# A change to a kernel

A Trainium2 kernel in raw Bass. Each change is traced through the code before it is run; then its result is given, and at the end why.

## The inputs

From the reference program:

~~~python
kernel_name = 'mk_adj_ffn_d2_adj_r2_fc4cd4'
~~~

The reference program's inputs, by name, type and shape:

~~~text
x: float32 [8, 1024, 128]
adj: float32 [8, 1024, 1024]
L0_gnn_W_w: float32 [128, 128]
L0_gnn_W_b: float32 [128]
L0_gnn_A: float32 [128, 128]
L0_gnn_gate_w: float32 [1, 256]
L0_gnn_gate_b: float32 [1]
L0_ffn_gamma: float32 [128]
L0_ffn_beta: float32 [128]
L0_ffn_Wr: float32 [128, 8]
L0_ffn_br: float32 [8]
L0_ffn_W1: float32 [8, 128, 256]
L0_ffn_b1: float32 [8, 256]
L0_ffn_W2: float32 [8, 256, 128]
L0_ffn_b2: float32 [8, 128]
L1_gnn_W: float32 [128, 128]
L1_gnn_b: float32 [128]
L1_gnn_alpha: float32 []
L1_ffn_Wr: float32 [128, 8]
L1_ffn_br: float32 [8]
L1_ffn_ln_g: float32 [8, 128]
L1_ffn_ln_b: float32 [8, 128]
L1_ffn_W1: float32 [8, 128, 512]
L1_ffn_b1: float32 [8, 512]
L1_ffn_W2: float32 [8, 512, 128]
L1_ffn_b2: float32 [8, 128]
~~~

## The kernel

This version passes the check below. Parts that the changes do not touch are left out, as marked.

~~~python
import concourse.bass as bass
from concourse import mybir
from contextlib import ExitStack
import numpy as np
P = 128
D = 128
NB = 8
T = 8
NODES = P * T
NTOK = NB * NODES
E = 8
TOPK = 2
HID = (256, 512)
CH = tuple(h // P for h in HID)
EPS = 1e-5
BIG = 3.0e38
TILE = 256
HALVES = TILE // P
NTILES = -(-((NTOK * TOPK + E * (TILE - 1)) // TILE) // 4) * 4
REGION = NTOK + TILE
SPARE = E * REGION
ZROWS = SPARE + (NTILES - NTOK * TOPK // TILE) * TILE
ROW = D + 2
NSPARE = (ZROWS - SPARE) // TILE
PADS = E + NSPARE
YROWS = NTOK * TOPK + PADS * TILE
WSCALE = 64.0
_WIDTHS = [
# ... lines 29 to 38 left out
NPARAM = _at
GROUPS = ((0, 3), (3, 6), (6, 8))
LN_STAT = ((T + 6, T + 8), (T + 6, T + 7))
LN_RATE = tuple(tuple(a + 4 for a in s) for s in LN_STAT)
LN_ALL = (LN_RATE[0], (LN_RATE[1][0], LN_RATE[1][1] + 2))
Y_ADDED = 2
CMB_GROUP, CMB_USED, CMB_ALL = (3, 1), (9, 3), (9 + 2 + T, 3)
R1_LOGITS, R1_GAP, R1_ALL = 1, (9, 10), (14, 15)
R2_BASE, R2_ALL = 6, 10
ZL_ALL = 4
NPREP = 9
def moe_gnn(nc, x, adj, params, w1_0, w2_0, w1_1, w2_1, out):
    f32, f16, i32, u32 = mybir.dt.float32, mybir.dt.float16, mybir.dt.int32, mybir.dt.uint32
    ALU, ACT, AX = mybir.AluOpType, mybir.ActivationFunctionType, mybir.AxisListType
    ds = bass.ds
    ctx = ExitStack()
    with ctx:
        def sb(name, shape, dt=f32):
            return ctx.enter_context(nc.sbuf_tensor(name, shape, dt))
        def sem(name):
            return ctx.enter_context(nc.semaphore(name))
        zq = [nc.dram_tensor(f"zq{l}", [ZROWS, ROW], f32).ap() for l in range(2)]
        yq = [nc.dram_tensor(f"yq{l}", [YROWS, D], f32).ap() for l in range(2)]
        xs = [nc.dram_tensor(f"xs{l}", [NTOK, D], f32).ap() for l in range(2)]
# ... lines 63 to 67 left out
        col = lambda name: par[:, COL[name][0]:COL[name][1]]
# ... lines 69 to 74 left out
        ident16 = sb("ident16", [P, P], f16)
# ... lines 76 to 79 left out
        xin = [sb(f"xin{i}", [P, T, D]) for i in range(2)]
# ... lines 81 to 86 left out
        dif = sb("dif", [P, T, D])
        x3 = [sb(f"x3_{i}", [P, T, D]) for i in range(2)]
# ... lines 89 to 105 left out
        M = sb("M", [P, T + 1, E], f16)
        pos, pp = sb("pos", [P, T, E]), sb("pp", [P, TOPK, T, E])
        alias = lambda buf, a, b: buf[:, :, :].rearrange("p a b -> p (a b)")[:, a:b]
        yflat = yin[:, :, :, :].rearrange("p a b c -> p (a b c)")
        zr = [yflat[:, i * HALVES * ROW:(i + 1) * HALVES * ROW].rearrange("p (s f) -> p s f", s=HALVES) for i in range(4)]
        ye = [alias(xin[0], i * HALVES * D, (i + 1) * HALVES * D).rearrange("p (s f) -> p s f", s=HALVES) for i in range(4)]
        wst = [alias(z, 0, 1024).rearrange("p (k n) -> p k n", k=2), zT[:, :].rearrange("p (k n) -> p k n", k=2)]
        padflat = alias(adjs[1], 0, PADS * HALVES * ROW)
        padrow = padflat.rearrange("p (k s f) -> p k s f", k=PADS, s=HALVES)
        ylast = [yin[:, :, :, :],
                 adjs[0][:, 0:2, :].rearrange("p a b -> p (a b)").rearrange("p (t k d) -> p t k d", t=T, k=TOPK)]
        h32 = [alias(n1[i], 0, 1024) for i in range(2)]
        h16 = [alias(dif, 0, 1024).bitcast(f16).rearrange("p (k n) -> p k n", k=2),
               alias(z, 0, 1024).bitcast(f16).rearrange("p (k n) -> p k n", k=2)]
        zTe = [hT[:, 256 * i:256 * i + 256].bitcast(f16) for i in range(2)]
        yT = [hT[:, 512 + 256 * i:768 + 256 * i] for i in range(2)]
        le = alias(n1[0], 0, NTILES * E).rearrange("p (i e) -> p i e", e=E)
# ... lines 123 to 125 left out
        ti = hT[:, 512:512 + 4 * NTILES].rearrange("p (k i) -> p k i", i=NTILES)
        bank = [ctx.enter_context(nc.psum_tensor(f"bank{i}", [P, 512], f32)) for i in range(8)]
        acc, trb, hb, pb = bank[0:2], bank[2:4], bank[4:6], bank[6:8]
        zt_ps = trb[0][:, 0:256].bitcast(f16)
        hid_ps = [[bank[0], bank[1]], [bank[4], bank[5]]]
        yT_ps, y_ps = pb[0], pb[1]
        s_par, s_prep, s_prepT, s_tab, s_tabc = (
            sem(n) for n in ("s_par", "s_prep", "s_prepT", "s_tab", "s_tabc"))
        class Layer:
            def __init__(self, l):
# ... lines 136 to 149 left out
                self.spare, self.pad_built = s("spare"), s("pad_built")
                self.w_in, self.w_hi, self.w_lo = [s("w_in0"), s("w_in1")], s("w_hi"), s("w_lo")
                self.b1_ps, self.b1_done = s("b1_ps"), s("b1_done")
                self.zr_in, self.y_st = [s(f"zr_in{i}") for i in range(4)], [s(f"y_st{i}") for i in range(4)]
                self.zt_ready, self.zt_done, self.hps, self.gelu = s("zt_ready"), s("zt_done"), s("hps"), s("gelu")
                self.hhi, self.h16 = s("hhi"), s("h16")
                self.yT_ps, self.yT_done, self.y_ps, self.y_done = s("yT_ps"), s("yT_done"), s("y_ps"), s("y_done")
        LY = [Layer(0), Layer(1)]
        f_in, f_sum, f_out = [sem("f_in0"), sem("f_in1")], sem("f_sum"), [sem("f_out0"), sem("f_out1")]
        f_add, s_tick = sem("f_add"), sem("s_tick")
        class Steps:
            def __init__(self, eng, s, per_call):
                self.eng, self.s, self.per = eng, s, per_call
            def begin(self, call):
                self.first, self.k = call * self.per, 0
            def put(self, ins):
                ins.then_inc(self.s, 1)
                self.k += 1
            def sync(self):
                self.eng.wait_ge(self.s, self.first + self.k)
            def link(self, ins):
                self.put(ins)
                self.sync()
            def end(self):
                assert self.k == self.per, (self.k, self.per)
        def batches(eng, step):
            step(0, 0, 0, 0)
            step(1, 0, 1, 1)
            with eng.Fori(1, NB // 2 - 1) as u:
                step(2 * u, u, 0, 2)
                step(2 * u + 1, u, 1, 3)
            step(NB - 2, NB // 2 - 1, 0, NB - 2)
            step(NB - 1, NB // 2 - 1, 1, NB - 1)
        def tiles(eng, step):
            for j in range(4):
                step(j, 0, j, j)
            with eng.Fori(1, NTILES // 4 - 1) as u:
                for j in range(4):
                    step(4 * u + j, u, j, 4 + j)
            for j in range(4):
                step(NTILES - 4 + j, NTILES // 4 - 1, j, NTILES - 4 + j)
        block = ctx.enter_context(nc.Block())
        @block.sync
        def _(sp):
            sp.dma_start(par[:, :], params).then_inc(s_par, 16)
            def load_x(l, b, u, j, least):
                y = LY[l]
                if least >= 2:
                    sp.wait_ge(y.cmb, CMB_ALL[l] * (b - 2) + CMB_USED[l])
                src = x_v if l == 0 else xs_v[0]
                sp.dma_start(xin[j][:, :, :], src[ds(b * P, P), :, :]).then_inc(y.x_in[j], 16)
                if l == 1:
                    if least >= 1:
                        sp.wait_ge(y.ln[0], LN_ALL[0][1] * (b - 1) + Y_ADDED)
                    sp.dma_start(yin[:, :, :, :], yq_v[0][ds(b * P, P), :, :, :]).then_inc(y.x_in[j], 16)
            def load_adj(l, b, u, j, least):
                y = LY[l]
                if least >= 2:
                    sp.wait_ge(y.acc_ready, 2 * b - 2)
                elif l == 1:
                    sp.wait_ge(LY[0].acc_ready, 2 * NB)
                for c in range(4):
                    sp.dma_start(adjs[j][:, 2 * c:2 * c + 2, :],
                                 adj[ds(b * T + 2 * c, 2), :, :].rearrange("t p i -> p t i")).then_inc(y.adj_in[j][c], 16)
            def store_x3(l, b, u, j, least):
                sp.wait_ge(LY[l].cmb, CMB_ALL[l] * (b + 1))
                sp.dma_start(xs_v[l][ds(b * P, P), :, :], x3[j][:, :, :]).then_inc(LY[l].x3_stored[j], 16)
            def graph(l):
                if l == 1:
                    for s in LY[0].y_st:
                        sp.wait_ge(s, 32 * (NTILES // 4))
                    for s in LY[0].x3_stored:
                        sp.wait_ge(s, 16 * (NB // 2))
                for b in range(2):
                    load_x(l, b, 0, b, b)
                    if l == 0:
                        load_adj(l, b, 0, b, b)
                def step(b, u, j, least):
                    if least < NB - 2:
                        load_adj(l, b + 2, u + 1, j, least + 2)
                        load_x(l, b + 2, u + 1, j, least + 2)
                    store_x3(l, b, u, j, least)
                batches(sp, step)
            def experts(l):
                y = LY[l]
                sp.wait_ge(s_tab, 3 * (l + 1))
                sp.wait_ge(y.pad_built, 2)
                for e in range(E):
                    first = sp.value_load(padtab[0:1, e:e + 1], min_val=e * REGION, max_val=e * REGION + NTOK)
                    sp.dma_start(zq[l][ds(first, TILE), :].rearrange("(s p) f -> p s f", p=P),
                                 padrow[:, e, :, :]).then_inc(y.pads, 16)
                for k in range(NSPARE):
                    sp.dma_start(zq[l][SPARE + k * TILE:SPARE + (k + 1) * TILE, :].rearrange("(s p) f -> p s f", p=P),
                                 padrow[:, E + k, :, :]).then_inc(y.spare, 16)
                sp.wait_ge(y.pads, 16 * E)
                for s in y.scat:
                    sp.wait_ge(s, 16 * TOPK * T * (NB // 2))
                def step(i, u, j, least):
                    row = sp.value_load(tab[0:1, 1, ds(i, 1)], min_val=0, max_val=ZROWS - TILE)
                    if least >= 4:
                        sp.wait_ge(y.y_st[j], 32 * u)
                    sp.dma_start(zr[j][:, :, :], zq[l][ds(row, TILE), :].rearrange("(s p) f -> p s f", p=P))\
                        .then_inc(y.zr_in[j], 16)
                    if l == 0 and least in (2, 3):
                        if least == 3:
                            sp.wait_ge(y.spare, 16 * NSPARE)
                        load_adj(1, least - 2, 0, least - 2, least - 2)
                for j in range(4):
                    step(j, 0, j, j)
                with sp.Fori(1, NTILES // 4 - 2) as u:
                    for j in range(4):
                        step(4 * u + j, u, j, 4 + j)
                sp.wait_ge(y.spare, 16 * NSPARE)
                for i in range(NTILES - NSPARE, NTILES):
                    step(i, i // 4, i % 4, i)
            graph(0)
            experts(0)
            graph(1)
            experts(1)
            for s in LY[1].y_st:
                sp.wait_ge(s, 32 * (NTILES // 4))
            for s in LY[1].x3_stored:
                sp.wait_ge(s, 16 * (NB // 2))
            def load_last(b, j):
                sp.dma_start(xin[j][:, :, :], xs_v[1][b * P:(b + 1) * P, :, :]).then_inc(f_in[j], 16)
                sp.dma_start(ylast[j], yq_v[1][b * P:(b + 1) * P, :, :, :]).then_inc(f_in[j], 16)
            load_last(0, 0)
            load_last(1, 1)
            for b in range(NB):
                j = b % 2
                sp.wait_ge(f_sum, b + 1)
                sp.dma_start(out_v[b * P:(b + 1) * P, :, :], xin[j][:, :, :]).then_inc(f_out[j], 16)
                if b + 2 < NB:
                    sp.wait_ge(f_out[j], 16 * (b // 2 + 1))
# ... lines 284 to 287 left out
        def _(act):
            def seeds(y, i, call, n, least):
                act.wait_ge(y.ln[i], LN_ALL[i][y.l] * call + LN_STAT[i][y.l])
                act.activation(ln_l[i][:, 0:n, :], ln_v[i][:, 0:n, :], ACT.Ln).then_inc(y.seed[i], 1)
                act.wait_ge(y.seed[i], 2 * call + 1)
                act.activation(ln_y[i][:, 0:n, :], ln_l[i][:, 0:n, :], ACT.Exp, scale=-0.5).then_inc(y.seed[i], 1)
            def normalise(y, i, call, dst, src):
                act.wait_ge(y.ln[i], LN_ALL[i][y.l] * call + LN_RATE[i][y.l])
                for t in range(T):
                    ins = act.activation(dst[:, t, :], src[:, t, :], ACT.Identity,
                                         bias=ln_m[i][:, t:t + 1], scale=ln_r[i][:, 0, t:t + 1])
                ins.then_inc(y.norm[i], 1)
            def ln1(l, n, j, least):
                y = LY[l]
                seeds(y, 0, n, 1, least)
                if least >= 2:
                    act.wait_ge(y.cmb, CMB_ALL[l] * (n - 2) + CMB_USED[l])
                normalise(y, 0, n, n1[j], xin[j])
            def t1_evac(l, n, least, hf):
                y = LY[l]
                if least >= 1 and hf == 0:
                    act.wait_ge(y.h_ready, 3 * n)
                act.wait_ge(y.t1_ready, 2 * n + hf + 1)
                act.activation(n1T[:, 512 * hf:512 * hf + 512], trb[hf][:, :], ACT.Copy).then_inc(y.t1_done, 1)
            def t2_evac(l, n, least, hf):
                y = LY[l]
                if least >= 1 and hf == 0:
                    act.wait_ge(y.lg_ready, n)
                act.wait_ge(y.t2_ready, 2 * n + hf + 1)
                act.activation(zT[:, 512 * hf:512 * hf + 512], trb[hf][:, :], ACT.Copy).then_inc(y.t2_done, 1)
            def acc_evac(l, b, least, hf):
                y = LY[l]
                act.wait_ge(y.acc_ready, 2 * b + hf + 1)
                if not (least == 0 and hf == 0):
                    act.wait_ge(y.hT_ready, 2 * b + hf)
                if l == 0:
                    act.activation(hpc[:, 0, :], acc[hf][:, :], ACT.Copy).then_inc(y.acc_done, 1)
                else:
                    act.activation(hpc[:, 0, :], acc[hf][:, :], ACT.Relu)
                    act.activation(hpc[:, 1, :], acc[hf][:, :], ACT.Relu, scale=-1.0).then_inc(y.acc_done, 1)
            def routing_exp(l, n):
                y = LY[l]
                act.wait_ge(y.r1, R1_ALL[l] * n + R1_GAP[l])
                act.activation(rt_e[:, :], rt_d[:, :], ACT.Exp).then_inc(y.rt_e, 1)
            def load_weights(l, e):
                j = e % 2
                act.dma_start(wst[j][:, 0, 0:HID[l]], w1_d[l][e]).then_inc(LY[l].w_in[j], 16)
                act.dma_start(wst[j][:, 1, 0:HID[l]], w2_d[l][e]).then_inc(LY[l].w_in[j], 16)
            def graph(l):
                y = LY[l]
                ln1(l, 0, 0, 0)
                ln1(l, 1, 1, 1)
                for hf in range(2):
                    t1_evac(l, 0, 0, hf)
                load_weights(l, 0)
                load_weights(l, 1)
                for e in range(E):
                    j = e % 2
                    act.wait_ge(y.w_in[j], 32 * (e // 2 + 1))
                    act.activation(w1q[l][:, e, 0, :], wst[j][:, 0, 0:HID[l]], ACT.Copy,
                                   scale=g64[:, l, e:e + 1]).then_inc(y.w_hi, 1)
                    act.activation(w2q[l][:, e, 0, :], wst[j][:, 1, 0:HID[l]], ACT.Copy,
                                   scale=WSCALE).then_inc(y.w_hi, 1)
                    if e + 2 < E:
                        act.wait_ge(y.w_hi, 2 * (e + 1))
                        act.wait_ge(y.w_lo, 2 * (e + 1))
                        act.wait_ge(y.b1_ps, e + 1)
                        load_weights(l, e + 2)
                def step(b, u, j, least):
                    acc_evac(l, b, least, 0)
                    if least < NB - 1:
                        for hf in range(2):
                            t1_evac(l, b + 1, least + 1, hf)
                    acc_evac(l, b, least, 1)
                    if least >= 1:
                        for hf in range(2):
                            t2_evac(l, b - 1, least - 1, hf)
                        routing_exp(l, b - 1)
                    if l == 0:
                        act.wait_ge(y.cmb, CMB_ALL[0] * b + CMB_USED[0])
                        act.activation(ge[:, :], gl[:, :], ACT.Exp, scale=-1.0).then_inc(y.gate_e, 1)
                    seeds(y, 1, b, 1 + l, least)
                    normalise(y, 1, b, z, x3[j])
                    act.wait_ge(y.norm[1], b + 1)
                    if least >= 2:
                        act.wait_ge(y.scat[j], 16 * TOPK * T * u)
                    act.activation(zrow16[j][:, :, 0, 0:D], z[:, :, :], ACT.Copy).then_inc(y.zhi, 1)
                    if least < NB - 2:
                        ln1(l, b + 2, j, least + 2)
                batches(act, step)
                for hf in range(2):
                    t2_evac(l, NB - 1, NB - 1, hf)
                routing_exp(l, NB - 1)
            def experts(l):
                y = LY[l]
                act.wait_ge(s_tab, 3 * (l + 1))
                def expert(i):
                    return act.value_load(tab[0:1, 0, ds(i, 1)], min_val=0, max_val=E - 1)
                def gelu(i, least):
                    e = expert(i)
                    k = least % 2
                    if least >= 2:
                        act.wait_ge(y.h16, i - 1)
                    for c in range(CH[l]):
                        if c % 2 == 0:
                            act.wait_ge(y.hps, CH[l] // 2 * i + c // 2 + 1)
                        ins = act.activation(h32[k][:, 256 * c:256 * c + 256],
                                             hid_ps[k][c // 2][:, 256 * (c % 2):256 * (c % 2) + 256], ACT.Gelu,
                                             bias=b1tab[l][:, ds(e * CH[l] + c, 1)], scale=1.0 / WSCALE)
                        if c % 2 == 1:
                            ins.then_inc(y.gelu, 1)
                def yt(i, least):
                    e = expert(i)
                    k = least % 2
                    act.wait_ge(y.yT_ps, i + 1)
                    if least >= 2:
                        act.wait_ge(y.y_ps, i - 1)
                    act.activation(yT[k], yT_ps[:, 0:TILE], ACT.Identity,
                                   bias=col(f"b2_{l}")[:, ds(e, 1)], scale=1.0 / WSCALE).then_inc(y.yT_done, 1)
                def step(i, u, j, least):
                    gelu(i, least)
                    if least >= 1:
                        yt(i - 1, least - 1)
                tiles(act, step)
                yt(NTILES - 1, NTILES - 1)
            act.wait_ge(s_par, 16)
            act.wait_ge(s_prep, NPREP)
            for l in range(2):
# ... lines 416 to 418 left out
        def _(pe):
            ident = col("ident_gate")[:, 0:P]
            def t1(l, n, least):
                y, j = LY[l], least % 2
                pe.wait_ge(y.norm[0], n + 1)
                for hf in range(2):
                    if least >= 1:
                        pe.wait_ge(y.t1_done, 2 * n - 1 + hf)
                    if least >= 3:
                        pe.wait_ge(y.t2_done, 2 * (n - 3) + hf + 1)
                    for t in range(4):
                        ins = pe.transpose(trb[hf][:, t * P:t * P + P], n1[j][:, 4 * hf + t, :], ident)
                    ins.then_inc(y.t1_ready, 1)
            def h_rows(l, n, least):
                y = LY[l]
                w = col(f"wt{l}")
                for g, (a, b) in enumerate(GROUPS):
                    pe.wait_ge(y.t1_done, 2 * n + (1 if g == 0 else 2))
                    if least >= 1 or g == 2:
                        pe.wait_ge(y.h_done, 3 * n + (g == 2))
# ... lines 439 to 508 left out
            def graph(l):
                y = LY[l]
                t1(l, 0, 0)
                h_rows(l, 0, 0)
                for e in range(E):
                    pe.wait_ge(y.w_in[e % 2], 32 * (e // 2 + 1))
                    beta = col("beta") if l == 0 else col("lnb")[:, e:e + 1]
                    for c in range(CH[l]):
                        k = e * CH[l] + c
                        ins = pe.matmul(pb[1][:, k:k + 1], wst[e % 2][:, 0, c * P:c * P + P], beta, start=True, stop=True)
                    ins.then_inc(y.b1_ps, 1)
                def step(b, u, j, least):
                    aggregate(l, b, u, least, 0)
                    if least < NB - 1:
                        t1(l, b + 1, least + 1)
                    aggregate(l, b, u, least, 1)
                    if least >= 1:
                        t2(l, b - 1, least - 1, least == NB - 1)
                    if least < NB - 1:
                        h_rows(l, b + 1, least + 1)
                    if least >= 1:
                        logits(l, b - 1, least - 1, least == NB - 1)
                    if least == 0:
                        pe.wait_ge(y.b1_done, 1)
                        pe.wait_ge(s_prep, NPREP + 1)
                    hp_rows(l, b, least)
                    if least >= 1:
                        ranks(l, b - 1, least - 1, least == NB - 1)
                batches(pe, step)
                t2(l, NB - 1, NB - 1, True)
                logits(l, NB - 1, NB - 1, True)
                ranks(l, NB - 1, NB - 1, True)
            def experts(l):
                y = LY[l]
                nb = CH[l] // 2
                pe.wait_ge(s_tab, 3 * (l + 1))
                def expert(i):
                    return pe.value_load(tab[0:1, 0, ds(i, 1)], min_val=0, max_val=E - 1)
                def turn(i, u, least):
                    j = least % 4
                    pe.wait_ge(y.zr_in[j], 16 * u + 16)
                    if least >= 1:
                        pe.wait_ge(y.zt_done, i)
                    rows = zr[j][:, :, :].bitcast(f16)
                    for k in range(2):
                        for s in range(HALVES):
                            ins = pe.transpose(zt_ps[:, (2 * k + s) * P:(2 * k + s + 1) * P],
                                               rows[:, s, k * D:k * D + D], ident16[:, :])
                    ins.then_inc(y.zt_ready, 1)
                def up(i, least):
                    k = least % 2
                    e = expert(i)
                    pe.wait_ge(y.zt_done, i + 1)
                    if least >= 2:
                        pe.wait_ge(y.gelu, nb * (i - 1))
                    for c in range(CH[l]):
                        o = hid_ps[k][c // 2][:, 256 * (c % 2):256 * (c % 2) + 256]
                        for n, (w, v) in enumerate(((0, 0), (0, 1), (1, 0))):
                            ins = pe.matmul(o, w1q[l][:, ds(e, 1), w, c * P:c * P + P],
                                            zTe[k][:, 256 * v:256 * v + 256], start=(n == 0), stop=(n == 2))
                        if c % 2 == 1:
                            ins.then_inc(y.hps, 1)
                def down(i, least):
                    k = least % 2
                    e = expert(i)
                    pe.wait_ge(y.h16, i + 1)
                    if least >= 1:
                        pe.wait_ge(y.yT_done, i)
                    for c in range(CH[l]):
                        for n, (w, v) in enumerate(((0, 0), (0, 1), (1, 0))):
                            ins = pe.matmul(yT_ps[:, 0:TILE], w2q[l][:, ds(e, 1), w, c * P:c * P + P],
                                            h16[k][:, v, 256 * c:256 * c + 256],
                                            start=(c == 0 and n == 0), stop=(c == CH[l] - 1 and n == 2))
                    ins.then_inc(y.yT_ps, 1)
                def turn_back(i, least):
                    k = least % 2
                    pe.wait_ge(y.yT_done, i + 1)
                    if least >= 1:
                        pe.wait_ge(y.y_done, i)
                    for s in range(HALVES):
                        ins = pe.transpose(y_ps[:, s * P:s * P + P], yT[k][:, s * P:s * P + P], ident)
                    ins.then_inc(y.y_ps, 1)
                turn(0, 0, 0)
                def step(i, u, j, least):
                    if least >= 2:
                        turn_back(i - 2, least - 2)
                    if least < NTILES - 1:
                        turn(i + 1, u + (j == 3), least + 1)
                    up(i, least)
                    if least >= 1:
                        down(i - 1, least - 1)
                tiles(pe, step)
                turn_back(NTILES - 2, NTILES - 2)
                down(NTILES - 1, NTILES - 1)
                turn_back(NTILES - 1, NTILES - 1)
            pe.wait_ge(s_par, 16)
            pe.wait_ge(s_prep, NPREP)
            pe.matmul(pb[0][:, 0:E], beta_b[:, :], col("wr0"), start=True, stop=True).then_inc(s_prepT, 1)
            for l in range(2):
                graph(l)
                experts(l)
        @block.vector
        def _(dve):
            V = nc.vector
# ... lines 613 to 649 left out
            def prepare():
                ops = [
                    V.tensor_copy(tri16[:, :], col("before")),
                    V.tensor_copy(ones16[:, :], col("ones")),
                    V.tensor_copy(ident16[:, :], col("ident_gate")[:, 0:P]),
                    V.tensor_scalar(gwr[:, :], col("wr0"), col("gamma"), None, ALU.mult),
                    V.tensor_scalar(beta_b[:, :], col("ones"), col("beta"), None, ALU.mult),
                    V.tensor_scalar(g64[:, 0, :], col("ones")[:, 0:E], col("gamma"), WSCALE, ALU.mult, ALU.mult),
                    V.tensor_scalar(g64[:, 1, :], col("lng"), WSCALE, None, ALU.mult),
                    V.tensor_scalar(nalpha[:, :], col("alpha"), -1.0, None, ALU.mult),
                    V.memset(M[:, :, :], 0.0),
                ]
                for ins in ops:
                    ins.then_inc(s_prep, 1)
                dve.wait_ge(s_prep, len(ops))
                assert len(ops) == NPREP
                dve.wait_ge(s_prepT, 1)
                tt_(br0f[:, :], pb[0][:, 0:E], col("br0"), ALU.add).then_inc(s_prep, 1)
                dve.wait_ge(s_prep, NPREP + 1)
            def graph(l):
# ... lines 670 to 673 left out
                W = D + 1 if l == 0 else D
                bias = col(f"bias{l}")
                def ln1_stats(n, u, j):
                    ln1.begin(n)
                    dve.wait_ge(y.x_in[j], (16 + 16 * l) * (u + 1))
                    if l == 1:
                        for k in range(TOPK):
                            ln1.link(tt_(xin[j][:, :, :], xin[j][:, :, :], yin[:, :, k, :], ALU.add))
                    statistics(y, 0, xin[j], ln1)
                def h_evac(n, least):
                    j = least % 2
                    if least >= 2:
                        dve.wait_ge(y.acc_ready, 2 * n - 2)
                    for g, (a, b) in enumerate(GROUPS):
                        dve.wait_ge(y.h_ready, 3 * n + g + 1)
                        src = hb[g % 2][:, 0:(b - a) * (D + 1)].rearrange("p (t w) -> p t w", w=D + 1)[:, :, 0:W]
                        tt_(h[j][:, a:b, 0:W], src, bt(bias, b - a), ALU.add).then_inc(y.h_done, 1)
                def hT_evac(b, hf):
                    dve.wait_ge(y.acc_done, 2 * b + hf + 1)
                    o = hT[:, 512 * hf:512 * hf + 512]
                    if l == 0:
                        ins = V.scalar_tensor_tensor(out=o, in0=hpc[:, 0, :], scalar=0.2, in1=hpc[:, 0, :],
                                                     op0=ALU.mult, op1=ALU.max)
                    else:
                        ins = V.scalar_tensor_tensor(out=o, in0=hpc[:, 1, :], scalar=nalpha[:, 0:1],
                                                     in1=hpc[:, 0, :], op0=ALU.mult, op1=ALU.add)
                    ins.then_inc(y.hT_ready, 1)
# ... lines 701 to 709 left out
                    def choose(src, m, oh):
                        r1.link(tt_(cand[:, :, :], src[:, :, :], bc(m[:, :], E), ALU.is_equal))
                        r1.link(tt_(cand[:, :, :], cand[:, :, :], bt(col("rev"), T), ALU.mult))
                        r1.link(V.tensor_reduce(c1[:, :], cand[:, :, :], AX.X, ALU.max))
                        r1.link(tt_(oh[:, :, :], bt(col("rev"), T), bc(c1[:, :], E), ALU.is_equal))
# ... lines 715 to 756 left out
                def gate(b, j):
                    dve.wait_ge(y.gate_e, b + 1)
                    cmb.link(V.tensor_scalar(gc[:, :], ge[:, :], 1.0, None, ALU.add))
                    cmb.link(V.reciprocal(gc[:, :], gc[:, :]))
                    for t in range(T):
                        cmb.put(V.scalar_tensor_tensor(out=x3[j][:, t, :], in0=dif[:, t, :], scalar=gc[:, t:t + 1],
                                                       in1=x3[j][:, t, :], op0=ALU.mult, op1=ALU.add))
                def rows(b, u, j):
                    zl.begin(b)
                    dve.wait_ge(y.zhi, b + 1)
                    zl.link(tt_(zrow16[j][:, :, 0, D:2 * D], z[:, :, :], zrow16[j][:, :, 0, 0:D], ALU.subtract))
                    zl.put(V.tensor_copy(zrow16[j][:, :, 1, 0:2 * D], zrow16[j][:, :, 0, 0:2 * D]))
                    zl.link(V.tensor_copy(zrowu[j][:, :, :, D], tid[:, :].rearrange("p (t k) -> p t k", k=TOPK)))
                    zl.put(V.tensor_scalar(tid[:, :], tid[:, :], float(NODES * TOPK), None, ALU.add))
                    zl.end()
# ... lines 772 to 789 left out
                def step(b, u, j, least):
                    hT_evac(b, 0)
                    hT_evac(b, 1)
                    if least < NB - 1:
                        h_evac(b + 1, least + 1)
                    if least >= 1:
                        route_1(b - 1)
                    combine(b, u, j, least)
                    if least >= 1:
                        route_2(b - 1, u, 1 - j)
                    if l == 0:
                        gate(b, j)
                    cmb.sync()
                    cmb.end()
                    ln2.begin(b)
                    statistics(y, 1, x3[j], ln2)
                    inverse_root(y, 1, b, least, ln2)
                    if least < NB - 2:
                        ln1_stats(b + 2, u + 1, j)
                    rows(b, u, j)
                    if least < NB - 2:
                        inverse_root(y, 0, b + 2, least + 2, ln1)
# ... lines 812 to 837 left out
            def experts(l):
                y = LY[l]
                nb = CH[l] // 2
                dve.wait_ge(s_tab, 3 * (l + 1))
                def z_evac(i, least):
                    k = least % 2
                    dve.wait_ge(y.zt_ready, i + 1)
                    if least >= 2:
                        dve.wait_ge(y.hps, nb * (i - 1))
                    V.tensor_copy(zTe[k], zt_ps).then_inc(y.zt_done, 1)
                def split(i, least):
                    k, n = least % 2, HID[l] * TILE // P
                    dve.wait_ge(y.gelu, nb * (i + 1))
                    if least >= 2:
                        dve.wait_ge(y.yT_ps, i - 1)
                    V.tensor_copy(h16[k][:, 0, 0:n], h32[k][:, 0:n]).then_inc(y.hhi, 1)
                    dve.wait_ge(y.hhi, i + 1)
                    tt_(h16[k][:, 1, 0:n], h32[k][:, 0:n], h16[k][:, 0, 0:n], ALU.subtract).then_inc(y.h16, 1)
                def y_evac(i, least):
                    j = least % 4
                    dve.wait_ge(y.y_ps, i + 1)
                    for s in range(HALVES):
                        ins = V.tensor_scalar(ye[j][:, s, :], y_ps[:, s * P:s * P + P], zr[j][:, s, D + 1:D + 2],
                                              None, ALU.mult)
                    ins.then_inc(y.y_done, 1)
                z_evac(0, 0)
                def step(i, u, j, least):
                    if least < NTILES - 1:
                        z_evac(i + 1, least + 1)
                    if least >= 1:
                        split(i - 1, least - 1)
                    if least >= 2:
                        y_evac(i - 2, least - 2)
                tiles(dve, step)
                y_evac(NTILES - 2, NTILES - 2)
                split(NTILES - 1, NTILES - 1)
                y_evac(NTILES - 1, NTILES - 1)
            dve.wait_ge(s_par, 16)
            prepare()
            for l in range(2):
# ... lines 878 to 880 left out
            for b in range(NB):
                j = b % 2
                dve.wait_ge(f_in[j], 32 * (b // 2 + 1))
                tt_(xin[j][:, :, :], xin[j][:, :, :], ylast[j][:, :, 0, :], ALU.add).then_inc(f_add, 1)
                dve.wait_ge(f_add, b + 1)
                tt_(xin[j][:, :, :], xin[j][:, :, :], ylast[j][:, :, 1, :], ALU.add).then_inc(f_sum, 1)
        @block.gpsimd
        def _(pool):
            def pass_on(call):
                pool.wait_ge(s_tick, call + 1)
                pool.tensor_tensor(tick[:, 2:3], tick[:, 0:1], tick[:, 1:2], ALU.add).then_inc(s_tick, 1)
            pool.wait_ge(s_par, 16)
            pool.memset(tick[:, :], 0.0).then_inc(s_tick, 1)
            pool.wait_ge(s_tick, 1)
            for l in range(2):
                y = LY[l]
                def send(b, u, j, least):
                    if least == NB - 1:
                        pool.wait_ge(y.acc_ready, 2 * NB)
                        pool.memset(padflat, 0.0).then_inc(y.pad_built, 1)
                        pool.wait_ge(y.pad_built, 1)
                        pool.tensor_copy(padrow[:, :, :, D].bitcast(u32),
                                         col("pad_dest").rearrange("p (k s) -> p k s", s=HALVES)).then_inc(y.pad_built, 1)
                    pool.wait_ge(y.zl, ZL_ALL * (b + 1))
                    pool.wait_ge(y.r2, R2_ALL * (b + 1))
                    pass_on(l * (NB + NTILES) + b)
                    for t in range(T):
                        for k in range(TOPK):
                            pool.indirect_dma_start(
                                out=zq[l], out_offset=bass.IndirectOffsetOnAxis(ap=idx[j][:, t, k:k + 1], axis=0),
                                in_=zrow[j][:, t, k, :], in_offset=None).then_inc(y.scat[j], 16)
                batches(pool, send)
                def give_back(i, u, j, least):
                    pool.wait_ge(y.y_done, i + 1)
                    pass_on(l * (NB + NTILES) + NB + i)
                    for s in range(HALVES):
                        pool.indirect_dma_start(
                            out=yq[l],
                            out_offset=bass.IndirectOffsetOnAxis(ap=zr[j][:, s, D:D + 1].bitcast(u32), axis=0),
                            in_=ye[j][:, s, :], in_offset=None).then_inc(y.y_st[j], 16)
                tiles(pool, give_back)
def _columns(**given):
    import numpy as _np
    a = _np.zeros((P, NPARAM), _np.float32)
    for name, v in given.items():
        lo, hi = COL[name]
        a[:, lo:hi] = v
    return a
def kernel(**inputs):
# ... lines 930 to 950 left out
        before=(p[:, None] < p[None, :]), ones=1.0, rev=E - _np.arange(E), region=_np.arange(E) * REGION,
# ... lines 952 to 957 left out
    down = lambda w, l: w.reshape(E, CH[l], P, D).transpose(0, 2, 1, 3).reshape(E, P, HID[l])
# ... lines 959 to 965 left out
    args = [nc.dram_tensor(k, v.shape, _mybir.dt.from_np(v.dtype), kind="ExternalInput").ap() for k, v in arrays.items()]
    out = nc.dram_tensor("out_dram", (NTOK, D), _mybir.dt.float32, kind="ExternalOutput").ap()
# ... lines 968 to 971 left out
~~~

## The check

Each version is built for the chip and then run in the instruction-level simulator with its race detector on. The run must end, and the outputs must be finite and agree with the reference within bounds. A version can fail by a data race, a semaphore race, a deadlock, NaN or inf, wrong values, a read of memory that it has not written, or a refusal by the build. The simulator fills memory that was never written with NaN and refuses most reads of bytes that still belong to an earlier tile.

## Change 1, to the kernel above

~~~diff
--- before.py
+++ after.py
@@ -16,7 +16,7 @@
 BIG = 3.0e38
 TILE = 256
 HALVES = TILE // P
-NTILES = -(-((NTOK * TOPK + E * (TILE - 1)) // TILE) // 4) * 4
+NTILES = -(-((NTOK * TOPK + E * (TILE - 1)) // TILE) // 8) * 8
 REGION = NTOK + TILE
 SPARE = E * REGION
 ZROWS = SPARE + (NTILES - NTOK * TOPK // TILE) * TILE
@@ -107,7 +107,8 @@
         pos, pp = sb("pos", [P, T, E]), sb("pp", [P, TOPK, T, E])
         alias = lambda buf, a, b: buf[:, :, :].rearrange("p a b -> p (a b)")[:, a:b]
         yflat = yin[:, :, :, :].rearrange("p a b c -> p (a b c)")
-        zr = [yflat[:, i * HALVES * ROW:(i + 1) * HALVES * ROW].rearrange("p (s f) -> p s f", s=HALVES) for i in range(4)]
+        zplace = [yflat[:, i * HALVES * ROW:(i + 1) * HALVES * ROW] for i in range(7)] + [alias(xin[1], 0, HALVES * ROW)]
+        zr = [a.rearrange("p (s f) -> p s f", s=HALVES) for a in zplace]
         ye = [alias(xin[0], i * HALVES * D, (i + 1) * HALVES * D).rearrange("p (s f) -> p s f", s=HALVES) for i in range(4)]
         wst = [alias(z, 0, 1024).rearrange("p (k n) -> p k n", k=2), zT[:, :].rearrange("p (k n) -> p k n", k=2)]
         padflat = alias(adjs[1], 0, PADS * HALVES * ROW)
@@ -115,8 +116,7 @@
         ylast = [yin[:, :, :, :],
                  adjs[0][:, 0:2, :].rearrange("p a b -> p (a b)").rearrange("p (t k d) -> p t k d", t=T, k=TOPK)]
         h32 = [alias(n1[i], 0, 1024) for i in range(2)]
-        h16 = [alias(dif, 0, 1024).bitcast(f16).rearrange("p (k n) -> p k n", k=2),
-               alias(z, 0, 1024).bitcast(f16).rearrange("p (k n) -> p k n", k=2)]
+        h16 = [alias(a, 0, 1024).bitcast(f16).rearrange("p (k n) -> p k n", k=2) for a in (dif, z, x3[0], x3[1])]
         zTe = [hT[:, 256 * i:256 * i + 256].bitcast(f16) for i in range(2)]
         yT = [hT[:, 512 + 256 * i:768 + 256 * i] for i in range(2)]
         le = alias(n1[0], 0, NTILES * E).rearrange("p (i e) -> p i e", e=E)
@@ -126,9 +126,9 @@
         ti = hT[:, 512:512 + 4 * NTILES].rearrange("p (k i) -> p k i", i=NTILES)
         bank = [ctx.enter_context(nc.psum_tensor(f"bank{i}", [P, 512], f32)) for i in range(8)]
         acc, trb, hb, pb = bank[0:2], bank[2:4], bank[4:6], bank[6:8]
-        zt_ps = trb[0][:, 0:256].bitcast(f16)
+        zt_ps = [a[:, 0:256].bitcast(f16) for a in trb]
         hid_ps = [[bank[0], bank[1]], [bank[4], bank[5]]]
-        yT_ps, y_ps = pb[0], pb[1]
+        yT_ps, y_ps = pb[0], [pb[1][:, 0:TILE], pb[1][:, TILE:2 * TILE]]
         s_par, s_prep, s_prepT, s_tab, s_tabc = (
             sem(n) for n in ("s_par", "s_prep", "s_prepT", "s_tab", "s_tabc"))
         class Layer:
@@ -150,11 +150,12 @@
                 self.spare, self.pad_built = s("spare"), s("pad_built")
                 self.w_in, self.w_hi, self.w_lo = [s("w_in0"), s("w_in1")], s("w_hi"), s("w_lo")
                 self.b1_ps, self.b1_done = s("b1_ps"), s("b1_done")
-                self.zr_in, self.y_st = [s(f"zr_in{i}") for i in range(4)], [s(f"y_st{i}") for i in range(4)]
                 self.zt_ready, self.zt_done, self.hps, self.gelu = s("zt_ready"), s("zt_done"), s("hps"), s("gelu")
                 self.hhi, self.h16 = s("hhi"), s("h16")
                 self.yT_ps, self.yT_done, self.y_ps, self.y_done = s("yT_ps"), s("yT_done"), s("y_ps"), s("y_done")
         LY = [Layer(0), Layer(1)]
+        zr_in, y_st = [sem(f"zr_in{i}") for i in range(8)], [sem(f"y_st{i}") for i in range(8)]
+        ROUNDS = NTILES // 8
         f_in, f_sum, f_out = [sem("f_in0"), sem("f_in1")], sem("f_sum"), [sem("f_out0"), sem("f_out1")]
         f_add, s_tick = sem("f_add"), sem("s_tick")
         class Steps:
@@ -180,14 +181,20 @@
                 step(2 * u + 1, u, 1, 3)
             step(NB - 2, NB // 2 - 1, 0, NB - 2)
             step(NB - 1, NB // 2 - 1, 1, NB - 1)
-        def tiles(eng, step):
-            for j in range(4):
-                step(j, 0, j, j)
-            with eng.Fori(1, NTILES // 4 - 1) as u:
-                for j in range(4):
-                    step(4 * u + j, u, j, 4 + j)
-            for j in range(4):
-                step(NTILES - 4 + j, NTILES // 4 - 1, j, NTILES - 4 + j)
+        def tiles(eng, step, expert=None):
+            def run(first, u, least):
+                e = []
+                if expert is not None:
+                    e = [expert(first - 1), expert(first - 2)] if least else [None, None]
+                for j in range(8):
+                    if expert is not None:
+                        e = [expert(first + j)] + e[0:2]
+                    step(first + j, u, j, least + j, e)
+                return e
+            run(0, 0, 0)
+            with eng.Fori(1, NTILES // 8 - 1) as u:
+                run(8 * u, u, 8)
+            return run(NTILES - 8, NTILES // 8 - 1, NTILES - 8)
         block = ctx.enter_context(nc.Block())
         @block.sync
         def _(sp):
@@ -216,8 +223,8 @@
                 sp.dma_start(xs_v[l][ds(b * P, P), :, :], x3[j][:, :, :]).then_inc(LY[l].x3_stored[j], 16)
             def graph(l):
                 if l == 1:
-                    for s in LY[0].y_st:
-                        sp.wait_ge(s, 32 * (NTILES // 4))
+                    for s in y_st:
+                        sp.wait_ge(s, 32 * ROUNDS)
                     for s in LY[0].x3_stored:
                         sp.wait_ge(s, 16 * (NB // 2))
                 for b in range(2):
@@ -244,30 +251,28 @@
                 sp.wait_ge(y.pads, 16 * E)
                 for s in y.scat:
                     sp.wait_ge(s, 16 * TOPK * T * (NB // 2))
-                def step(i, u, j, least):
+                for s in y.x3_stored:
+                    sp.wait_ge(s, 16 * (NB // 2))
+                def step(i, u, j, least, e):
                     row = sp.value_load(tab[0:1, 1, ds(i, 1)], min_val=0, max_val=ZROWS - TILE)
-                    if least >= 4:
-                        sp.wait_ge(y.y_st[j], 32 * u)
+                    if least >= 8:
+                        sp.wait_ge(y_st[j], 32 * (ROUNDS * l + u))
+                    if least == NTILES - NSPARE:
+                        sp.wait_ge(y.spare, 16 * NSPARE)
                     sp.dma_start(zr[j][:, :, :], zq[l][ds(row, TILE), :].rearrange("(s p) f -> p s f", p=P))\
-                        .then_inc(y.zr_in[j], 16)
-                    if l == 0 and least in (2, 3):
-                        if least == 3:
+                        .then_inc(zr_in[j], 16)
+                    if l == 0 and least in (6, 7):
+                        if least == 6:
                             sp.wait_ge(y.spare, 16 * NSPARE)
-                        load_adj(1, least - 2, 0, least - 2, least - 2)
-                for j in range(4):
-                    step(j, 0, j, j)
-                with sp.Fori(1, NTILES // 4 - 2) as u:
-                    for j in range(4):
-                        step(4 * u + j, u, j, 4 + j)
-                sp.wait_ge(y.spare, 16 * NSPARE)
-                for i in range(NTILES - NSPARE, NTILES):
-                    step(i, i // 4, i % 4, i)
+                        load_adj(1, least - 6, 0, least - 6, least - 6)
+                assert NSPARE <= 8
+                tiles(sp, step)
             graph(0)
             experts(0)
             graph(1)
             experts(1)
-            for s in LY[1].y_st:
-                sp.wait_ge(s, 32 * (NTILES // 4))
+            for s in y_st:
+                sp.wait_ge(s, 32 * 2 * ROUNDS)
             for s in LY[1].x3_stored:
                 sp.wait_ge(s, 16 * (NB // 2))
             def load_last(b, j):
@@ -383,8 +388,7 @@
                 act.wait_ge(s_tab, 3 * (l + 1))
                 def expert(i):
                     return act.value_load(tab[0:1, 0, ds(i, 1)], min_val=0, max_val=E - 1)
-                def gelu(i, least):
-                    e = expert(i)
+                def gelu(i, e, least):
                     k = least % 2
                     if least >= 2:
                         act.wait_ge(y.h16, i - 1)
@@ -396,20 +400,17 @@
                                              bias=b1tab[l][:, ds(e * CH[l] + c, 1)], scale=1.0 / WSCALE)
                         if c % 2 == 1:
                             ins.then_inc(y.gelu, 1)
-                def yt(i, least):
-                    e = expert(i)
-                    k = least % 2
+                def yt(i, e, least):
                     act.wait_ge(y.yT_ps, i + 1)
+                    act.activation(yT[least % 2], yT_ps[:, 0:TILE], ACT.Identity,
+                                   bias=col(f"b2_{l}")[:, ds(e, 1)], scale=1.0 / WSCALE).then_inc(y.yT_done, 1)
+                def step(i, u, j, least, e):
+                    gelu(i, e[0], least)
                     if least >= 2:
-                        act.wait_ge(y.y_ps, i - 1)
-                    act.activation(yT[k], yT_ps[:, 0:TILE], ACT.Identity,
-                                   bias=col(f"b2_{l}")[:, ds(e, 1)], scale=1.0 / WSCALE).then_inc(y.yT_done, 1)
-                def step(i, u, j, least):
-                    gelu(i, least)
-                    if least >= 1:
-                        yt(i - 1, least - 1)
-                tiles(act, step)
-                yt(NTILES - 1, NTILES - 1)
+                        yt(i - 2, e[2], least - 2)
+                e = tiles(act, step, expert)
+                yt(NTILES - 2, e[1], NTILES - 2)
+                yt(NTILES - 1, e[0], NTILES - 1)
             act.wait_ge(s_par, 16)
             act.wait_ge(s_prep, NPREP)
             for l in range(2):
@@ -545,19 +546,16 @@
                 def expert(i):
                     return pe.value_load(tab[0:1, 0, ds(i, 1)], min_val=0, max_val=E - 1)
                 def turn(i, u, least):
-                    j = least % 4
-                    pe.wait_ge(y.zr_in[j], 16 * u + 16)
-                    if least >= 1:
-                        pe.wait_ge(y.zt_done, i)
+                    j, k = least % 8, least % 2
+                    pe.wait_ge(zr_in[j], 16 * (ROUNDS * l + u + 1))
                     rows = zr[j][:, :, :].bitcast(f16)
-                    for k in range(2):
+                    for v in range(2):
                         for s in range(HALVES):
-                            ins = pe.transpose(zt_ps[:, (2 * k + s) * P:(2 * k + s + 1) * P],
-                                               rows[:, s, k * D:k * D + D], ident16[:, :])
+                            ins = pe.transpose(zt_ps[k][:, (2 * v + s) * P:(2 * v + s + 1) * P],
+                                               rows[:, s, v * D:v * D + D], ident16[:, :])
                     ins.then_inc(y.zt_ready, 1)
-                def up(i, least):
+                def up(i, e, least):
                     k = least % 2
-                    e = expert(i)
                     pe.wait_ge(y.zt_done, i + 1)
                     if least >= 2:
                         pe.wait_ge(y.gelu, nb * (i - 1))
@@ -568,12 +566,9 @@
                                             zTe[k][:, 256 * v:256 * v + 256], start=(n == 0), stop=(n == 2))
                         if c % 2 == 1:
                             ins.then_inc(y.hps, 1)
-                def down(i, least):
-                    k = least % 2
-                    e = expert(i)
+                def down(i, e, least):
+                    k = least % 4
                     pe.wait_ge(y.h16, i + 1)
-                    if least >= 1:
-                        pe.wait_ge(y.yT_done, i)
                     for c in range(CH[l]):
                         for n, (w, v) in enumerate(((0, 0), (0, 1), (1, 0))):
                             ins = pe.matmul(yT_ps[:, 0:TILE], w2q[l][:, ds(e, 1), w, c * P:c * P + P],
@@ -583,23 +578,25 @@
                 def turn_back(i, least):
                     k = least % 2
                     pe.wait_ge(y.yT_done, i + 1)
-                    if least >= 1:
-                        pe.wait_ge(y.y_done, i)
+                    if least >= 2:
+                        pe.wait_ge(y.y_done, i - 1)
                     for s in range(HALVES):
-                        ins = pe.transpose(y_ps[:, s * P:s * P + P], yT[k][:, s * P:s * P + P], ident)
+                        ins = pe.transpose(y_ps[k][:, s * P:s * P + P], yT[k][:, s * P:s * P + P], ident)
                     ins.then_inc(y.y_ps, 1)
                 turn(0, 0, 0)
-                def step(i, u, j, least):
+                def step(i, u, j, least, e):
+                    if least < NTILES - 1:
+                        turn(i + 1, u + (j == 7), least + 1)
+                    up(i, e[0], least)
+                    if least >= 3:
+                        turn_back(i - 3, least - 3)
                     if least >= 2:
-                        turn_back(i - 2, least - 2)
-                    if least < NTILES - 1:
-                        turn(i + 1, u + (j == 3), least + 1)
-                    up(i, least)
-                    if least >= 1:
-                        down(i - 1, least - 1)
-                tiles(pe, step)
+                        down(i - 2, e[2], least - 2)
+                e = tiles(pe, step, expert)
+                turn_back(NTILES - 3, NTILES - 3)
+                down(NTILES - 2, e[1], NTILES - 2)
                 turn_back(NTILES - 2, NTILES - 2)
-                down(NTILES - 1, NTILES - 1)
+                down(NTILES - 1, e[0], NTILES - 1)
                 turn_back(NTILES - 1, NTILES - 1)
             pe.wait_ge(s_par, 16)
             pe.wait_ge(s_prep, NPREP)
@@ -844,34 +841,36 @@
                     dve.wait_ge(y.zt_ready, i + 1)
                     if least >= 2:
                         dve.wait_ge(y.hps, nb * (i - 1))
-                    V.tensor_copy(zTe[k], zt_ps).then_inc(y.zt_done, 1)
+                    V.tensor_copy(zTe[k], zt_ps[k]).then_inc(y.zt_done, 1)
                 def split(i, least):
                     k, n = least % 2, HID[l] * TILE // P
+                    o = h16[least % 4]
                     dve.wait_ge(y.gelu, nb * (i + 1))
-                    if least >= 2:
-                        dve.wait_ge(y.yT_ps, i - 1)
-                    V.tensor_copy(h16[k][:, 0, 0:n], h32[k][:, 0:n]).then_inc(y.hhi, 1)
+                    V.tensor_copy(o[:, 0, 0:n], h32[k][:, 0:n]).then_inc(y.hhi, 1)
                     dve.wait_ge(y.hhi, i + 1)
-                    tt_(h16[k][:, 1, 0:n], h32[k][:, 0:n], h16[k][:, 0, 0:n], ALU.subtract).then_inc(y.h16, 1)
-                def y_evac(i, least):
+                    tt_(o[:, 1, 0:n], h32[k][:, 0:n], o[:, 0, 0:n], ALU.subtract).then_inc(y.h16, 1)
+                def y_evac(i, u, least):
                     j = least % 4
                     dve.wait_ge(y.y_ps, i + 1)
+                    if least >= 4:
+                        dve.wait_ge(y_st[(least - 4) % 8], 32 * (ROUNDS * l + u + 1))
                     for s in range(HALVES):
-                        ins = V.tensor_scalar(ye[j][:, s, :], y_ps[:, s * P:s * P + P], zr[j][:, s, D + 1:D + 2],
-                                              None, ALU.mult)
+                        ins = V.tensor_scalar(ye[j][:, s, :], y_ps[least % 2][:, s * P:s * P + P],
+                                              zr[least % 8][:, s, D + 1:D + 2], None, ALU.mult)
                     ins.then_inc(y.y_done, 1)
                 z_evac(0, 0)
-                def step(i, u, j, least):
+                def step(i, u, j, least, e):
                     if least < NTILES - 1:
                         z_evac(i + 1, least + 1)
                     if least >= 1:
                         split(i - 1, least - 1)
-                    if least >= 2:
-                        y_evac(i - 2, least - 2)
+                    if least >= 3:
+                        y_evac(i - 3, u - (j < 7), least - 3)
                 tiles(dve, step)
-                y_evac(NTILES - 2, NTILES - 2)
+                y_evac(NTILES - 3, (NTILES - 7) // 8, NTILES - 3)
                 split(NTILES - 1, NTILES - 1)
-                y_evac(NTILES - 1, NTILES - 1)
+                y_evac(NTILES - 2, (NTILES - 6) // 8, NTILES - 2)
+                y_evac(NTILES - 1, (NTILES - 5) // 8, NTILES - 1)
             dve.wait_ge(s_par, 16)
             prepare()
             for l in range(2):
@@ -910,14 +909,14 @@
                                 out=zq[l], out_offset=bass.IndirectOffsetOnAxis(ap=idx[j][:, t, k:k + 1], axis=0),
                                 in_=zrow[j][:, t, k, :], in_offset=None).then_inc(y.scat[j], 16)
                 batches(pool, send)
-                def give_back(i, u, j, least):
+                def give_back(i, u, j, least, e):
                     pool.wait_ge(y.y_done, i + 1)
                     pass_on(l * (NB + NTILES) + NB + i)
                     for s in range(HALVES):
                         pool.indirect_dma_start(
                             out=yq[l],
                             out_offset=bass.IndirectOffsetOnAxis(ap=zr[j][:, s, D:D + 1].bitcast(u32), axis=0),
-                            in_=ye[j][:, s, :], in_offset=None).then_inc(y.y_st[j], 16)
+                            in_=ye[j % 4][:, s, :], in_offset=None).then_inc(y_st[j], 16)
                 tiles(pool, give_back)
 def _columns(**given):
     import numpy as _np
~~~

### Trace

1. Hunks in order.
- NTILES rounds to 8. NTOK=8192, (16384+2040)//256=71, so 72 before and after; NSPARE=8, ROUNDS=9.
- zr grows to 8 slots: seven in yin, one in xin[1].
- h16 grows to 4 slots: dif, z, x3[0], x3[1].
- zt_ps becomes banks 2 and 3. y_ps becomes two halves of pb[1], bank 7.
- zr_in and y_st become 8 semaphores each, shared by both layers.
- tiles() unrolls by 8 and passes the expert registers e.
- SP: new counts, a new x3_stored wait, load_adj moved to least 6 and 7, spare wait at least 64.
- ACT: yt lags by 2 and loses its y_ps wait.
- PE: turn loses its zt_done wait, down loses its yT_done wait, turn_back waits y_done >= i-1. The order is turn(i+1), up(i), turn_back(i-3), down(i-2).
- DVE: split loses its yT_ps wait. y_evac lags by 3 and gains a y_st wait.
- POOL: ye[j % 4], y_st[j].

2. Space and semaphores. yin holds T*TOPK*D = 2048 floats; 7*260 = 1820 fits. xin[1] holds 1024 floats and takes 260. x3[i] holds 1024 floats, which is 2048 f16, or [2,1024], matching n=1024 at l=1. The semaphore count was 2*(4+4)=16 and is now 8+8=16.

3. Expert list. In run(first), e starts as [first-1, first-2] and at step j becomes [i, i-1, i-2]. So e[0]=i and e[2]=i-2. On return e=[71,70,69], and the tails use e[1] for 70 and e[0] for 71. In run(0), e[2] is used from least 2, where e=[2,1,0]. Each run makes 10 value_loads, 28 in all on PE and ACT, against about 2 per step over 12 steps before. The Trainium skill does not say how many registers that costs.

4. SP counts. Slot j is stored once per round with two DMAs, +32. Loading tile 8u+j needs the store of tile 8(u-1)+j: 32*(9l+u). At l=0, u=1 that is 32. The layer ends at 288 = 32*ROUNDS, and both layers at 576. At l=1, least<8 has no wait. There zr in yin and xin[1] were last used by graph(1); the scat wait covers DVE's batch-7 rows, which come after its xin and yin reads. The `least == 64` spare wait falls on the first step of the last run. zr_in waits 16*(9l+u+1): turn(8) at j=7, u=0 passes u=1 and waits 32, the second load of slot 0. Counts agree.

5. load_adj(1,0) at least 6 writes adjs[0], and at least 7 writes adjs[1], which is padflat. The pads wait and the spare wait at least 6 both precede it. Closed by `sp.wait_ge(y.spare, 16 * NSPARE)`.

6. h16 in x3. split(2) writes x3[0], which store_x3 reads by DMA. SP waits x3_stored before any zr load. The chain zr_in, turn, z_evac, up, gelu, split carries that order to DVE. Slot reuse: split(i) overwrites what down(i-4) read. split(i) waits gelu(i), which waits hps of up(i). down(i-4) is issued in PE step i-2, before up(i). The Trainium skill, "PSUM — Partial Sum Buffer", states that matmuls complete in program order, so hps covers it.

7. zt_ps without the zt_done wait. turn(i+1) writes bank 2+(i+1)%2, last read by z_evac(i-1). up(i-1), in the previous PE step, waited zt_done >= i, which is z_evac(i-1). For turn(2): up(0) waited zt_done >= 1, ordering it after z_evac(0). The concurrent z_evac(i) reads the other bank, so the banks are apart.

8. yT_ps without the yT_done wait. down(i-2) overwrites bank 6, read by yt(i-3). turn_back(i-3) stands directly before it and waits yT_done >= i-2. down(0) has no earlier reader in this phase. In the tail, turn_back(69) precedes down(70) and turn_back(70) precedes down(71). Each down is covered.

9. yT without the y_ps wait. yt(n) writes yT[n%2], read by turn_back(n-2). yt(n) waits yT_ps >= n+1, from down(n) in PE step n+2. turn_back(n-2) was issued in step n+1, so PE completion order covers it.

10. ye slot. y_evac(n) with n=i-3 must follow the store of tile n-4=i-7. Inside the loop least=8+j, so the semaphore index is (least-7)%8=(j+1)%8, and (i-7)%8 is the same. The round of i-7 is u for j=7 and u-1 otherwise, as passed. At i=7, y_evac(4) waits y_st[0] >= 32. In the tail, tile 69 needs 65: round 65//8=8, slot 1. The counts are right. least%4 and least%8 of 8+j-3 match (i-3)%4 and (i-3)%8.

11. Deadlock? PE step i: turn_back(i-3) needs yt(i-3), in ACT step i-1, which needs down(i-3) from PE step i-1, and gelu(i-1), which needs up(i-1) and split(i-3). down(i-2) needs split(i-2) from DVE step i-1. DVE step i needs turn(i+1), gelu(i-1) and turn_back(i-3). turn(i+1) needs the store of tile i-7, long finished. No cycle appears.

12. y_ps. Both halves lie in bank 7: columns 0:256 and 256:512 of pb[1], on all 128 partitions. The old turn_back(i) waited `y_done >= i`, so every earlier y_evac had finished before PE wrote the bank. The new wait is `pe.wait_ge(y.y_done, i - 1)`, which means y_evac(i-2) is done. Does anything order turn_back(n+1) against y_evac(n)?
- turn_back(1), in PE step 4, has least=1 and no y_done wait. It waits yT_done >= 2 only.
- y_evac(0) sits at the end of DVE step 3, after z_evac(4) and split(2).
- PE waits before turn_back(1): turn(5) on zr_in, up(4) on zt_done >= 5 (z_evac(4), start of DVE step 3) and on gelu(2). down(1) in step 3 waited h16 >= 2, split(1), DVE step 2.
- yT_done >= 2 is yt(1) in ACT step 3. ACT's DVE wait there is gelu(3) on h16 >= 2, again DVE step 2.
- None of these follows y_evac(0). In the other direction, y_evac(0) waits y_ps >= 1 only.
- A middle trip repeats this: turn_back(n+1) in step n+4 knows z_evac(n+4) and y_evac(n-1), while y_evac(n) comes later in DVE step n+3.
So the PE transposes into columns 256:512 of bank 7 are unordered with the DVE tensor_scalar reads of columns 0:256. The Trainium skill, "PSUM — Partial Sum Buffer", states that two engines on one bank and quadrant collide even at disjoint columns, and that PSUM is to be guarded by bank and quadrant rather than by address. The bytes differ, but the bank is the same.

13. Left out and not guessed: __init__, tables, combine, the remaining graph parts.

14. Weighing. Steps 4 to 11 close on printed waits. Step 12 does not close: the missing order is structural, first at turn_back(1) against y_evac(0) in layer 0, and it recurs on every tile. A build refusal over register use (step 3) is possible but not shown by any printed line. The forecast is a PSUM bank conflict on bank 7, reported as a data race.

Verdict before the run: it fails with a data race (chance of passing: 25 in 100).

### Result

The version failed with a data race.

~~~text
PsumBankConflict: PSUM bank conflict (core 0): PE WRITE(bank7) and the earlier DVE READ(bank7) both use PSUM bank 7, partitions 0-31, and nothing orders them: the earlier instruction is DVE instruction #761 and engine PE is only synchronized with DVE instructions through #757.
Prior Instruction I-11843 : DVE TensorScalarPtr out=[dt.float32@xin0_set+128:[[1024, 128], [1, 128]]] in=[dt.float32@bank7_set+128:[[512, 128], [1, 128]], dt.float32@yin_set+259:[[2048, 128], [1, 1]]] op0=AluOpType.mult reverse0=False op1=AluOpType.bypass reverse1=False apply_transpose=False is_tensor_scalar_addr=False is_scalar_tensor_tensor=False is_tensor_tensor_scan=False negate_second_output=False  update:S[l0_y_done]++1
Current Instruction I-5593 :  PE Matmult wait:S[l0_yT_done]>=2 out=[dt.float32@bank7_set+256:[[512, 128], [1, 128]]] in=[dt.float32@params_set+129:[[1254, 128], [1, 128]], dt.float32@hT_set+768:[[1024, 128], [1, 128]]] start_tensor_calc=True stop_tensor_calc=True is_transpose=True tile_size=(128, 128) tile_position=(0, 0) 
~~~

## Trying a fix

Step 12 found this: the refused Matmult is turn_back(1), with `l0_yT_done`>=2 and its write at `bank7_set+256`; DVE instruction #761 is y_evac(0), updating `l0_y_done`, while PE knows DVE only through #757. PE must wait for every earlier bank 7 read.

~~~diff
--- before.py
+++ after.py
@@ -579,6 +579,6 @@
                     k = least % 2
                     pe.wait_ge(y.yT_done, i + 1)
-                    if least >= 2:
-                        pe.wait_ge(y.y_done, i - 1)
+                    if least >= 1:
+                        pe.wait_ge(y.y_done, i)
                     for s in range(HALVES):
                         ins = pe.transpose(y_ps[k][:, s * P:s * P + P], yT[k][:, s * P:s * P + P], ident)
~~~

turn_back(1) now waits for y_evac(0), and each turn_back(n) for y_evac(n-1), so bank 7 has one user at a time. The new risk is a cycle: turn_back(i-3) in PE step i needs y_evac(i-4) from DVE step i-1, which needs only turn(i), gelu(i-2), turn_back(i-4) and an older store. The tail follows the same order. Space and counts stay unchanged; a hidden fault in left-out lines remains possible. Chance of passing: 88 in 100.

The patched version passed the check.

The run confirms that `y_done >= i` orders every y_evac before the next transposes into bank 7; the patched version was not run on a chip. This is a cure. It gives up the overlap of `turn_back(i)` with `y_evac(i - 1)`: the two halves of `y_ps` stay, but buy no overlap. One buffer would now serve, and at l=1 the other seven banks are taken.

## Why change 1 failed

The rule that decides the case comes from the Trainium skill, "PSUM — Partial Sum Buffer": two engines must be ordered per bank and quadrant, whatever the columns. Before the change, `turn_back` waited for the evacuation of the previous tile, so the single buffer had one user at a time. On a chip, an overlap in time raises `PSUM_COLLISION` (status 1004) and the reader mostly gets wrong data, by the same page.

The trace in hindsight. Step 12 decided it, and named the pair the message reports. Step 3 has one false count: "Each run makes 10 value_loads". The first run makes 8, since `least` is 0 and `e` starts as `[None, None]`; 8+10+10 gives its total of 28. The register doubt of step 3 is settled: the version built and ran. Step 4's claim that the `scat` wait covers the last uses of `xin[1]` and `yin` rested partly on left-out lines such as `combine`, so "Steps 4 to 11 close on printed waits" in step 14 says too much for step 4. The patched version keeps the waits and counts that steps 4 to 10 rely on, and the check found no fault there.

To carry over. When a change double-buffers a PSUM tile and loosens the writer's wait by one trip, check that the two slots lie in different banks or quadrants. Two column halves of one bank, on the same quadrants, still need each PE write ordered, before or after, against every access of the other engine.
